# A change to a kernel

A Trainium2 kernel in raw Bass. Each change is traced through the code before it is run; then its result is given, and at the end why.

## The inputs

From the reference program:

~~~python
kernel_name = 'mk_seq_postln_d4_jaxref_r8_dfb3c9'
~~~

The reference program's inputs, by name, type and shape:

~~~text
L0_attn_x: float32 [8, 256, 128]
L0_attn_ln1_g: float32 [128]
L0_attn_ln1_b: float32 [128]
L0_attn_in_proj_w: float32 [256, 128]
L0_attn_conv_x_w: float32 [128, 1, 4]
L0_attn_conv_x_b: float32 [128]
L0_attn_conv_z_w: float32 [128, 1, 4]
L0_attn_conv_z_b: float32 [128]
L0_attn_x_proj_w: float32 [40, 128]
L0_attn_dt_proj_w: float32 [128, 8]
L0_attn_dt_proj_b: float32 [128]
L0_attn_A_log: float32 [128, 16]
L0_attn_Dp: float32 [128]
L0_attn_out_proj_w: float32 [128, 256]
L0_attn_ln2_g: float32 [128]
L0_attn_ln2_b: float32 [128]
L0_attn_mlp_w1: float32 [512, 128]
L0_attn_mlp_b1: float32 [512]
L0_attn_mlp_w2: float32 [128, 512]
L0_attn_mlp_b2: float32 [128]
L0_ffn_w_ln1: float32 [128]
L0_ffn_w_ln2: float32 [128]
L0_ffn_W_kvd: float32 [128, 32]
L0_ffn_W_qd: float32 [128, 32]
L0_ffn_W_ku: float32 [32, 64]
L0_ffn_W_qu: float32 [32, 64]
L0_ffn_W_vu: float32 [32, 128]
L0_ffn_W_ropeq: float32 [32, 64]
L0_ffn_W_ropek: float32 [128, 64]
L0_ffn_W_o: float32 [128, 128]
L0_ffn_Wg_s: float32 [128, 128]
L0_ffn_Wu_s: float32 [128, 128]
L0_ffn_Wd_s: float32 [128, 128]
L0_ffn_Wg_r: float32 [7, 128, 128]
L0_ffn_Wu_r: float32 [7, 128, 128]
L0_ffn_Wd_r: float32 [7, 128, 128]
L0_ffn_W_router: float32 [128, 7]
L0_ffn_routing_bias: float32 [7]
L1_attn_Wq: float32 [256, 128]
L1_attn_Wk: float32 [256, 128]
L1_attn_Wv: float32 [256, 128]
L1_attn_Wo: float32 [128, 256]
L1_ffn_w1: float32 [512, 128]
L1_ffn_b1: float32 [512]
L1_ffn_w2: float32 [128, 512]
L1_ffn_b2: float32 [128]
L2_attn_Wkqv: float32 [16, 128, 264]
L2_attn_bkqv: float32 [16, 264]
L2_attn_Wp: float32 [128, 128]
L2_attn_bp: float32 [128]
L2_ffn_router_w: float32 [8, 128]
L2_ffn_w1: float32 [8, 256, 128]
L2_ffn_b1: float32 [8, 256]
L2_ffn_w2: float32 [8, 128, 256]
L2_ffn_b2: float32 [8, 128]
L3_attn_W_attn: float32 [3072, 128]
L3_attn_b_attn: float32 [3072]
L3_attn_W_proj: float32 [128, 1024]
L3_attn_b_proj: float32 [128]
L3_ffn_gate_w: float32 [8, 128]
L3_ffn_wg: float32 [8, 128, 176]
L3_ffn_wu: float32 [8, 128, 176]
L3_ffn_wd: float32 [8, 176, 128]
L3_ffn_swg: float32 [128, 352]
L3_ffn_swu: float32 [128, 352]
L3_ffn_swd: float32 [352, 128]
~~~

## The kernel

This version passes the check below. Parts that the changes do not touch are left out, as marked.

~~~python
from contextlib import ExitStack
import numpy as np
import concourse.bass as bass
from concourse import mybir
F32 = mybir.dt.float32
BF16 = mybir.dt.bfloat16
ALU = mybir.AluOpType
ACT = mybir.ActivationFunctionType
AX = mybir.AxisListType
NB, T, D = 8, 256, 128
NC, NT = 4, 16
CH = 512
NEG = -1.0e30
OUTSIDE = -3.0e38
TAKEN = -3.3e38
BUDGET = 51 - 1
ROUNDS = (BUDGET + 7) // 8
WEIGHTS = [
# ... lines 19 to 27 left out
    [("wq", 1024), ("wk", 1024), ("wv", 1024), ("bq", 8), ("bk", 8), ("bv", 8), ("wp", 1024), ("bp", 128)],
    [("rt", 8), ("wg", 1792), ("wu", 1792), ("wd", 1792)],
]
WMAX = max(sum(n for _, n in w) for w in WEIGHTS) + 32
# ... lines 32 to 38 stand in the diff
LANES = 3
ROUTED = (1, 5, 7)
LANE = {0: 0, 1: 1, 2: 2, 3: 2}
PREP = -1
def places(entries):
    at, out = 0, {}
    for name, n in entries:
        out[name] = (at, n)
        at += n
# ... lines 48 to 78 stand in the diff
    "0.y": {"b": (1, 2, 1)}, "0.m": {"T": (3, 4, 1)}, "0.h": {"b": (0, 1, 1)},
    "0.o": {"b": (0, 1, 1)},
    "1.n": {"T": (0, 1, 1)}, "1.kq": {"b": (0, 1, 1), "c": (0, 1, 1)}, "1.v": {"b": (0, 1, 1)},
    "1.wo": {"b": (0, 1, 1)}, "1.m": {"T": (4, 5, 1)}, "1.rt": {"b": (0, 1, 1)}, "1.up": {"b": (0, 1, 1), "c": (0, 2, 1)},
# ... lines 83 to 100 left out
BEGIN = (2, 2)
THIRDS = {1: 5, 4: 5, 6: 4}
# ... lines 103 to 110 stand in the diff
for _b in range(2):
    HELD["2.o", 4 * _b] = [("O", 0, ("2.y", _b, 0), 4, 1), ("Q", 0, ("2.y", _b, 0), 4, 1)]
for _u in range(UNITS):
    HELD["1.sc", _u] = [(f"S{j}", 0, ("1.ex", 2 * _u + j // 2, 0), 1, 1) for j in range(4)]
# ... lines 115 to 130 left out
KINDS = sorted({k for e in EMITS.values() for k in e} | {"km_a", "km_v", "dA", "hc_v", "hc_g"})
def emits(name, n, g):
    if name == "0.hc":
        return {"hc_v" if g == "V" else "hc_g": (0, 1)}
# ... lines 135 to 145 stand in the diff
    return TILED.get((x.name, x.at), TILED.get(x.name, "F"))
def last_reader(i):
    return 4 * (i // 4) + 2 + i % 4 // 2
def stage_steps(s, c):
    out = []
    def add(name, n=0, *needs):
        out.append((name, n, needs))
# ... lines 153 to 183 left out
    if s == 0:
# ... lines 185 to 193 left out
        for q in range(16):
            by = "0.rb" if c == BEGIN[0] and q < BEGIN[1] else "0.rp"
            if by == "0.rb":
                if q == 0:
# ... lines 198 to 207 stand in the diff
            add("0.hc", q, ("0.st", q))
        for k in range(4):
# ... lines 210 to 327 left out
        self.i, self.free, self.full, self.done = i, free, full, done
# ... lines 329 to 331 left out
        self.parts, self.at = parts_of(name, n), 0
# ... lines 333 to 336 left out
        before = None
# ... lines 338 to 381 left out
    full, done, uses, close = [0] * 8, [0] * 8, {}, {}
    table, tiles = "e", "F"
# ... lines 384 to 416 left out
        more = 0.0
# ... lines 418 to 423 left out
        for role, last, fulls, gives in opened(x):
# ... lines 425 to 463 left out
    def wait_ge(self, sem, n):
        if n > self.seen.get(id(sem), 0):
            self.seen[id(sem)] = n
            self.e.wait_ge(sem, n)
# ... lines 468 to 473 left out
    def last(self):
        return self.sem, self.n
ROOM = 10912
def network(nc, x, ws, cf, cb, rep, rws, out):
    with ExitStack() as ctx:
# ... lines 479 to 482 left out
        order, uses = order_of_steps()
        counts = count_results(order)
        bank = [ctx.enter_context(nc.psum_tensor(f"bank{i}", [128, 512], F32)) for i in range(8)]
        full = [sem(f"full{i}") for i in range(8)]
        done = [sem(f"done{i}") for i in range(8)]
        has = {k: sem("has_" + k) for k in KINDS}
# ... lines 489 to 492 left out
        d_ew, d_er = [sem(f"d_ew{c}") for c in range(NC)], [sem(f"d_er{c}") for c in range(NC)]
# ... lines 494 to 497 left out
        W = [sb(f"W{i}", [128, (4520, WMAX + 1024)[i]], F32) for i in range(2)]
# ... lines 499 to 511 left out
        def cst(name, rows=128):
            a, n = cmap[name]
            return CF[0:rows, a:a + n]
# ... lines 515 to 517 left out
        def wt(s, name, lo=0, hi=128):
            a, n = wmaps[s][name]
            a += W_AT.get(s, 0)
            return W[W_IN[s]][lo:hi, a:a + n]
# ... lines 522 to 524 left out
        def st(c, at, n):
# ... lines 526 to 536 left out
        def ring0(c, q):
            return ar(c, 3640 + (q % STATES) * 512, 512)
# ... lines 539 to 545 stand in the diff
            i, lane = q % STATES, LANE[c]
            earlier = sum(LANE[k] == lane for k in range(c)) * len(range(i, 16, STATES))
            by_pe = lane == LANE[BEGIN[0]] and i < BEGIN[1]
            return d_rp[lane][i], 16 * (earlier + q // STATES + 1 - by_pe)
        def s1(c, k):
            return ar(c, k * 512, 512)
# ... lines 552 to 560 left out
        def tiles_of(s, c, g):
            px, k = pexp(s, c, g // 3), g % 3
            at = [j * 384 + 256 for j in range(4)] if k == 2 else [(2 * k + j) * 384 + i * 128 for j in range(2) for i in range(2)]
# ... lines 564 to 572 left out
        def yt(s, c):
            return s1(c, 8) if s == 1 else ar(c, 2080, 512)
        def hidden(s, c, n):
            k = n % HIDDEN[s]
            return ar(c, 6144 + k * 1024, 1024) if s == 5 else ar(c, (8736 if s == 1 else 8192) + k * 512, 512)
# ... lines 578 to 586 stand in the diff
        def spread(s, c):
            return d_er[c], 16 * {1: 1, 5: 2, 7: 6}[s]
# ... lines 589 to 598 left out
        def s3(c, k):
            return ar(c, k * 512, 512)
# ... lines 601 to 612 left out
        def head0(c, n):
            return ar(c, 5728 + n * 512, 512)
# ... lines 615 to 623 left out
        def u(role, name, c, n=0):
            return uses[role, name, c, n]
        def filled(x):
            return full[x.i], x.full
# ... lines 628 to 631 left out
        def after(kind, name, c, n=0, less=0):
            return has[kind], counts[kind, name, c, n] - less
# ... lines 634 to 653 left out
        def values(s, c, u, j, kt):
# ... lines 655 to 657 left out
            at = ((b * 2 + kt) * 4 + m) * 128 + 32 * j
            return vz(s, c)[:, at:at + 32]
        def values_in(s, c, t):
            v3 = vz(s, c)[:, t * 512:t * 512 + 544].rearrange("p (r x) -> p r x", x=136)[:, :, 0:128]
# ... lines 662 to 671 left out
        def _(e):
# ... lines 673 to 676 left out
            def load_w(s):
                n, at = ws[s].shape[1], W_AT.get(s, 0)
                e.dma_start(W[W_IN[s]][:, at:at + n], ws[s]).then_inc(d_w[s], 16)
# ... lines 680 to 694 left out
            for name, s, c, n, _ in order["D"]:
                if name == "0.wr":
                    on.wait_ge(*after("du", "0.du", c))
                    e.dma_start(rep[c], step0(c, 1)).then_inc(d_wr[c], 16)
                elif name == "0.rp":
                    g = group0(n)
                    on.wait_ge(d_wr[c], 16)
                    if n >= STATES:
                        y = uses["Y", "0.ac", c, 0]
                        on.wait_ge(full[y.i], y.full - 3 + (n - STATES) // 4)
                    e.dma_start(ring0(c, n), rep[c][8 * g:8 * g + 8, :].unsqueeze(0).to_broadcast([16, 8, 512])
# ... lines 706 to 716 stand in the diff
                                ).then_inc(d_er[c], 16)
                    if s == 7:
                        w2 = w.rearrange("(m i) t -> i m t", i=2)
                        for i in range(2):
                            e.dma_start(to[48 * i:48 * i + 48, 4096:6144].rearrange("p (m t) -> p m t", m=4),
                                        w2[i].unsqueeze(0).to_broadcast([48, 4, 512])).then_inc(d_er[c], 16)
                        ones = cf[0, cmap["one"][0]:cmap["one"][0] + 128]
                        e.dma_start(to[96:128, 4096:6144].rearrange("p (m t) -> p m t", m=16),
                                    ones.unsqueeze(0).unsqueeze(0).to_broadcast([32, 16, 128])).then_inc(d_er[c], 16)
# ... lines 726 to 733 left out
            e.wait_ge(d_out, 16 * NC)
        @block.tensor
        def _(e):
            on = Waits(e)
            def mm(o, lhsT, rhs, start=True, stop=True):
                return e.matmul(o, lhsT, rhs, start=start, stop=stop, skip_group_check=True)
# ... lines 740 to 758 left out
            for name, s, c, n, p in order["P"]:
# ... lines 760 to 783 left out
                elif name == "0.in":
                    b, ps = first(name, c, n)
                    on.wait_ge(*emptied(u("T", "0.n", c)))
                    on.wait_ge(*after("taps", "0.w", PREP))
# ... lines 788 to 800 left out
                elif name == "0.dt":
                    b, ps = first(name, c)
                    on.wait_ge(*emptied(u("b", "0.f", PREP)))
                    on.wait_ge(*emptied(u("b", "0.in", c, 0)))
                    mm(ps[:, :], wt(0, "dtw"), s0(c, 6)).then_inc(full[b.i], 1)
# ... lines 806 to 815 stand in the diff
                    b = uses["Y", "0.ac", c, 0]
# ... lines 817 to 824 left out
                elif name == "0.y":
                    b, ps = first(name, c)
                    on.wait_ge(*emptied(uses["Y", "0.ac", c, 0]))
                    on.wait_ge(*emptied(u("b", "0.in", c, 1)))
                    for j in range(4):
                        js = slice(j * 128, (j + 1) * 128)
# ... lines 831 to 837 left out
                elif name in ("0.o", "3.o"):
                    b, ps = first(name, c)
                    hid = [s0(c, 4 + k) if s == 0 else s3(c, k) for k in range(4)]
                    w2 = wt(0, "w2") if s == 0 else bw3[:, 512:1024]
# ... lines 842 to 860 left out
                elif name == "1.v":
# ... lines 862 to 865 left out
                    for j in range(4):
                        js = slice(j * 128, (j + 1) * 128)
                        ins = mm(ps[:, js], s1(c, 1)[:, js], wt(1, "wv"))
                    ins.then_inc(full[b.i], 1)
                elif name == "1.sc":
                    bb, m = unit_of(1, n)
                    t0 = bb * 256
# ... lines 873 to 885 left out
                elif name == "4.ex":
                    bb, m = unit_of(4, n // 2)
                    t0, k = bb * 256, cols_(4, c)
# ... lines 889 to 916 left out
                elif name in ("1.pv", "4.pv"):
                    bb, m = unit_of(s, n)
# ... lines 919 to 940 left out
                elif name == "1.wo":
                    b, ps = first(name, c)
                    on.wait_ge(*emptied(uses["Y", "1.pv", c, 0]))
                    for j in range(4):
                        js = slice(j * 128, (j + 1) * 128)
                        ins = mm(ps[:, js], yt(1, c)[:, js], wt(1, "wo"))
                    ins.then_inc(full[b.i], 1)
                elif name in ("1.rt", "5.r", "7.r"):
# ... lines 949 to 952 left out
                    for j in range(4):
                        ins = mm(ps[:, j * 8:j * 8 + 8], xt[:, j * 128:(j + 1) * 128], wt(s, "rt"))
                    ins.then_inc(full[b.i], 1)
                elif name in ("1.wt", "5.wt", "7.wt"):
# ... lines 957 to 965 stand in the diff
                        mm(ps[:, :], wt(s, w)[:, n * 128:(n + 1) * 128], xt).then_inc(full[b.i], 1)
                elif name in ("1.dn", "5.dn", "7.dn"):
                    o, h = uses["out", name, c, 0], hidden(s, c, n)
                    on.wait_ge(*free(o))
                    if n < SHARED[s]:
                        on.wait_ge(*emptied(u("c", f"{s}.up", c, n)))
                    else:
                        on.wait_ge(*after("gw", f"{s}.gw", c, n))
                    for j in range(4):
                        for f in range(1 + (s == 5)):
                            k = n * 2 + f if s == 5 else n
                            ins = mm(bank[o.i][:, j * 128:(j + 1) * 128], h[:, f * 512 + j * 128:f * 512 + (j + 1) * 128],
                                     wt(s, "w2" if s == 5 else "wd")[:, k * 128:(k + 1) * 128], n + j + f == 0, n == BLOCKS[s] - 1)
                    ins.then_inc(full[o.i], 1)
                elif name == "5.bb":
                    o = uses["out", "5.dn", c, 0]
# ... lines 982 to 988 stand in the diff
                    b, ps = first(name, c, n)
# ... lines 990 to 997 left out
                elif name == "2.h":
                    bb, x, two = n // 2, n % 2, [u(k, name, c, n) for k in "SR"]
                    for b in two:
                        on.wait_ge(*free(b))
                    for j in range(2):
                        on.wait_ge(*emptied(u("T", "2.u", c, 2 * bb + j)))
                    t0 = bb * 256
# ... lines 1005 to 1010 left out
                elif name == "2.o":
                    bb, h = n // 4, n % 4
# ... lines 1013 to 1030 left out
                elif name == "2.z":
# ... lines 1032 to 1034 left out
                    for j in range(4):
                        for h in range(2):
                            t0 = (j * 2 + h) * 128
# ... lines 1038 to 1078 left out
                elif name == "4.r":
                    b, ps = first(name, c)
                    on.wait_ge(*emptied(u("b", "4.a", PREP)))
# ... lines 1082 to 1084 left out
                elif name == "4.qk":
                    b, ps = first(name, c, n)
                    h = n % 4 * 4 + n // 4
                    on.wait_ge(*emptied(u("b", "4.g", PREP, n % 4)))
                    mm(ps[:, :], wt(4, "wq")[:, h * 128:(h + 1) * 128], cols_(4, c)).then_inc(full[b.i], 1)
                elif name == "4.w":
                    b, ps = first(name, c)
                    on.wait_ge(*emptied(uses["Y", "4.pv", c, 0]))
                    for j in range(4):
                        js = slice(j * 128, (j + 1) * 128)
                        ins = mm(ps[:, js], yt(4, c)[:, js], wt(4, "wp"))
                    ins.then_inc(full[b.i], 1)
                elif name == "5.up":
                    for b, ps, f in ((*first(name, c, n), 0), (*second(name, c, n), 1)):
                        at = (n * 2 + f) * 128
                        mm(ps[:, :], wt(5, "w1")[:, at:at + 128], cols_(5, c)).then_inc(full[b.i], 1)
# ... lines 1101 to 1103 left out
                elif name == "6.s" and p == 0:
                    b = u("S", name, c, n)
                    on.wait_ge(*free(b))
# ... lines 1107 to 1114 stand in the diff
                    on.wait_ge(*emptied(u("S", name, c, n)))
                    S, ps = sc6(c, n, 0), bank[b2.i]
                    mm(ps[:, 0:128], cst("low"), S[:, 0:128])
                    mm(ps[:, 128:384], cst("low"), S[:, 128:384], True, False)
                    mm(ps[:, 128:256], cst("one")[:, 0:128], S[:, 0:128], False, True).then_inc(full[b2.i], 1)
                elif name == "6.qk":
                    bb, m = unit_of(6, n)
# ... lines 1122 to 1126 left out
                elif name == "6.v":
                    b, ps = first(name, c, n)
                    bb, m = unit_of(6, n)
# ... lines 1130 to 1134 left out
                elif name == "6.o":
                    o = uses["out", "6.o", c, 0]
                    bb, m = unit_of(6, n)
                    if n == 0:
                        on.wait_ge(*free(o))
                    on.wait_ge(*emptied(u("Y", "6.pv", c, n)))
# ... lines 1141 to 1148 left out
        def _(e):
# ... lines 1150 to 1159 left out
            def evict(b, o, a):
                on.wait_ge(*filled(b))
                act(o, a, ACT.Copy).then_inc(done[b.i], 1)
# ... lines 1163 to 1172 left out
            for name, s, c, n, p in order["A"]:
# ... lines 1174 to 1275 left out
                elif name in ("1.ex", "4.ex", "6.ex"):
# ... lines 1277 to 1288 left out
                    ins.then_inc(has["ex"], 1)
# ... lines 1290 to 1294 left out
                elif name in ("1.tr", "4.tr", "6.tr"):
                    b = u("T", name, c, n)
                    if n >= THIRDS[s]:
                        on.wait_ge(*summed(s, c, (n - THIRDS[s]) // 3))
# ... lines 1299 to 1309 stand in the diff
                        on.wait_ge(*shared_out(s, c, n - HIDDEN[s]))
                    on.wait_ge(*filled(b))
# ... lines 1312 to 1327 left out
                elif name == "2.z":
                    for h in range(2):
                        b = u("TR"[h], name, c)
                        on.wait_ge(*filled(uses["Q", "2.o", c, 4]))
# ... lines 1332 to 1335 left out
                elif name == "3.h":
                    b = u("b", name, c, n)
                    on.wait_ge(*filled(b))
                    act(s3(c, n), bank[b.i][:, :], ACT.Gelu, bias=wt(3, "b1")[:, n:n + 1]).then_inc(done[b.i], 1)
# ... lines 1340 to 1342 left out
                elif name == "4.qk":
                    b, h = u("b", name, c, n), n % 4 * 4 + n // 4
                    if n >= 5:
                        on.wait_ge(*filled(u("S1", "4.ex", c, last_reader(n - 5))))
                    on.wait_ge(*emptied(u("b", "4.a", PREP)))
                    on.wait_ge(*filled(b))
# ... lines 1349 to 1355 stand in the diff
                        b = u("bc"[f], name, c, n)
                        if n >= HIDDEN[5]:
# ... lines 1358 to 1361 left out
                elif name == "6.p" and n == 1:
                    b = u("b", name, c, n)
                    on.wait_ge(*filled(b))
                    act(head0(c, 1), bank[b.i][:, :], ACT.Identity, bias=wt(6, "bk")[:, 0:1]).then_inc(done[b.i], 1)
                elif name == "6.qk":
                    b, m = u("c", name, c, n), unit_of(6, n)[1]
                    if n >= 2:
                        on.wait_ge(*filled(u("S1", "6.ex", c, 2 * n - 3)))
# ... lines 1370 to 1381 left out
        def _(e):
            on, own = Waits(e), Own(v_own)
            def tt(o, a, b, op):
                return e.tensor_tensor(o, a, b, op)
            def ts(o, a, s1_, s2_, op0, op1=None):
                return e.tensor_scalar(o, a, s1_, s2_, op0, op1) if op1 is not None else e.tensor_scalar(o, a, s1_, None, op0)
            def stt(o, a, s, b, op0, op1):
                return e.scalar_tensor_tensor(out=o, in0=a, scalar=s, in1=b, op0=op0, op1=op1)
            def reduce(o, a, op, negate=False):
                return e.tensor_reduce(o, a, AX.X, op, negate=negate)
# ... lines 1392 to 1400 left out
            def layer_norm(c, src, negate=True):
# ... lines 1402 to 1407 left out
                ts(st(c, 32, 4).rearrange("p (j t) -> p j t", t=1), mv[:, :, 1:2], 1e-5, None, ALU.add).then_inc(has["ve"], 1)
            def rms_norm(c, src):
# ... lines 1410 to 1415 left out
                tt(st(c, 32, 4).rearrange("p (j t) -> p j t", t=1), q3, mv[:, :, 1:2], ALU.add).then_inc(has["ve"], 1)
            def rms_inverse(name, c):
# ... lines 1418 to 1420 left out
                e.reciprocal(st(c, 52, 4), st(c, 48, 4)).then_inc(has["inv"], 1)
            def layer_apply(name, c, s, src, o):
                on.wait_ge(*after("rstd", name, c, s))
                for j in range(4):
                    js = slice(j * 128, (j + 1) * 128)
                    ins = ts(o[:, js], src[:, js], st(c, 24 + 2 * j, 1), st(c, 40 + j, 1), ALU.subtract, ALU.mult)
                return ins
            def v3(a):
# ... lines 1429 to 1448 stand in the diff
            on.wait_ge(d_c, 16)
            begun = set()
            for name, s, c, n, p in order["V"]:
# ... lines 1452 to 1506 left out
                elif name == "0.dr":
                    ex, dd = s0(c, 13), s0(c, 15)
# ... lines 1509 to 1578 left out
                elif name in ("1.ex", "4.ex", "6.ex"):
                    unit, h = n // 2, n % 2
                    bb, m = unit_of(s, unit)
# ... lines 1582 to 1625 left out
                elif name == "1.wo":
# ... lines 1627 to 1629 left out
                    tt(s1(c, 3), bank[b.i][:, :], rows(1, c), ALU.add).then_inc(done[b.i], 1)
                elif name == "1.m" and p == 0:
                    on.wait_ge(*emptied(u("b", "1.wo", c)))
                    rms_norm(c, s1(c, 3))
                elif name == "1.m":
                    b = u("T", name, c)
                    on.wait_ge(*filled(b))
# ... lines 1637 to 1659 stand in the diff
                    on.wait_ge(*emptied(b))
                    on.wait_ge(*filled(b2))
                    tt(h, bank[b2.i][:, :], h, ALU.mult).then_inc(done[b2.i], 1)
                elif name in ("1.e", "5.e", "7.e"):
# ... lines 1664 to 1666 left out
                    tt(to, bank[o.i][:, :], res, ALU.add).then_inc(done[o.i], 1)
# ... lines 1668 to 1672 left out
                elif name == "2.r" and p == 0:
                    sq, sm = wk2(c, n)[:, 1024:1536], wk2(c, n)[:, 1536:1568]
                    on.wait_ge(*after("sq", name, c, n))
                    reduce(sm[:, 0:8], sq.rearrange("p (h d) -> p h d", d=64), ALU.add).then_inc(has["ss"], 1)
                elif name == "2.r":
                    sm = wk2(c, n)[:, 1536:1568]
# ... lines 1679 to 1682 left out
                    e.reciprocal(v2(c)[:, n * 4:(n + 1) * 4, 64:65], norms2(c, n)[:, 4:8].unsqueeze(2)).then_inc(has["sn"], 1)
# ... lines 1684 to 1737 left out
                elif name == "4.a" and p == 0:
                    tt(pre[:, 16:32], wt(4, "bq"), wt(4, "bk"), ALU.mult).then_inc(has["qb"], 1)
                elif name == "4.a":
                    b = u("b", name, c)
                    on.wait_ge(*filled(b))
                    ts(pre[:, 32:80], bank[b.i][:, 0:48], SCALE4, None, ALU.mult).then_inc(done[b.i], 1)
                elif name == "4.r":
                    b = u("b", name, c)
                    on.wait_ge(*emptied(u("b", "4.a", PREP)))
                    on.wait_ge(*filled(b))
                    tt(row4(c).rearrange("p (i h) -> p i h", i=4), bank[b.i][:, 0:64].rearrange("p (i h) -> p i h", i=4),
                       pre[:, 64:80].unsqueeze(1).to_broadcast([128, 4, 16]), ALU.add).then_inc(done[b.i], 1)
                elif name == "4.qk":
                    b, h = u("b", name, c, n), n % 4 * 4 + n // 4
                    if n >= 5:
                        on.wait_ge(*filled(u("S1", "4.ex", c, last_reader(n - 5))))
                    on.wait_ge(*emptied(u("b", "4.a", PREP)))
                    on.wait_ge(*filled(b))
                    ts(q4(c, n), bank[b.i][:, :], SCALE4, pre[:, 32 + h:33 + h], ALU.mult, ALU.add).then_inc(done[b.i], 1)
                elif name == "4.w":
                    b = u("b", name, c)
                    on.wait_ge(*filled(b))
                    on.wait_ge(*after("x4", "4.x", c))
# ... lines 1761 to 1814 stand in the diff
                    stt(sc6(c, n, 0), bank[b.i][:, 0:384], 0.0, cst("relum"), ALU.max, ALU.mult).then_inc(done[b.i], 1)
                elif name == "6.s":
                    b2 = u("C", name, c, n)
                    on.wait_ge(*filled(b2))
                    stt(sc6(c, n, 1), bank[b2.i][:, 0:384], -1.0, cst("outm"), ALU.mult, ALU.add).then_inc(done[b2.i], 1)
                elif name == "6.m":
                    r, bb = n // 2, n % 2
                    R, N, m8 = sc6(c, bb, 0), sc6(c, bb, 1), sc6(c, bb, 2, 16)
                    src, k = N if r == 0 else R, BUDGET - 8 * r
                    if r == 0:
                        on.wait_ge(*emptied(u("C", "6.s", c, bb)))
# ... lines 1826 to 1836 left out
                elif name == "6.b":
                    R, N = sc6(c, n, 0), sc6(c, n, 1)
# ... lines 1839 to 1841 left out
                    tt(R, R, N, ALU.add).then_inc(has["bias"], 1)
# ... lines 1843 to 1900 left out
                    e.tensor_tensor(h, h, w, ALU.mult).then_inc(has["gw"], 1)
# ... lines 1902 to 1960 left out
def wide(a, rows=128):
    out = np.zeros((128, a.shape[1]), np.float32)
    out[0:a.shape[0]] = a
    return out
# ... lines 1965 to 1968 left out
def row(a, k=1):
    return wide(np.tile(a.reshape(1, -1), (1, k)))
def lay_out(i):
    g = lambda p: (lambda n: np.asarray(i[p + n]))
    out = []
    L = g("L0_attn_")
# ... lines 1975 to 1982 left out
    L = g("L0_ffn_")
    def heads(a, at, rot=False):
# ... lines 1985 to 2001 left out
    out.append({"ln1": cols(L("w_ln1")), "ln2": cols(L("w_ln2")),
# ... lines 2003 to 2005 left out
                "rb": np.tile(np.append(L("routing_bias"), np.float32(0.0)).reshape(1, 8), (128, 4)),
                "wg": cat(L("Wg_r"), L("Wg_s")), "wu": cat(L("Wu_r"), L("Wu_s")), "wd": cat(L("Wd_r"), L("Wd_s"))})
    L = g("L1_attn_")
    out.append({"wqkv": np.concatenate([L("Wq").T, L("Wk").T, L("Wv").T], 1), "wo": fold(L("Wo").T, 2)})
    L = g("L1_ffn_")
    out.append({"w1": fold(L("w1"), 4), "w2": L("w2"), "b1": cols(L("b1")), "b2": row(L("b2"))})
    L = g("L2_attn_")
    W, B = L("Wkqv"), L("bkqv")
    flat_ = lambda a: a.transpose(1, 0, 2).reshape(128, -1)
    turn = lambda a: a.transpose(2, 0, 1).reshape(128, -1)
    out.append({"wk": turn(W[:, :, 0:128]), "wq": turn(W[:, :, 128:256]), "wv": flat_(W[:, :, 256:264]),
                "bk": B[:, 0:128].T, "bq": B[:, 128:256].T, "bv": cols(B[:, 256:264]), "wp": L("Wp"),
# ... lines 2018 to 2024 stand in the diff
                "bk": cols(B[1024:2048]), "bv": cols(B[2048:3072]), "wp": fold(L("W_proj").T, 8),
                "bp": row(L("b_proj"))})
    L = g("L3_ffn_")
    def up(a, sh):
# ... lines 2029 to 2040 left out
        packed.append(np.ascontiguousarray(np.concatenate([d[n] for n, _ in entries], 1)))
    return packed
def constants():
# ... lines 2044 to 2056 left out
    relum = np.concatenate([(q < p) & (q != 0), (q != 0) & (p >= 0), q < p], 1).astype(np.float32)
    outm = np.concatenate([(q > p), np.zeros((128, 128), bool), q > p], 1).astype(np.float32) * np.float32(OUTSIDE)
    outm[outm == 0] = 0.0
    offd = np.concatenate([(q != p), np.ones((128, 128), bool), q != p], 1).astype(np.float32) * np.float32(NEG)
    d = {"ident": f(np.eye(128)), "cosk": cos, "sink": sin, "cosq": cos * sc, "sinq": sin * sc, "low": low,
         "stm": np.concatenate([tri, np.ones((128, 128), np.float32), tri], 1), "relum": relum,
# ... lines 2063 to 2069 stand in the diff
    cb = np.concatenate([b[n] for n, _ in CONSTB], 1).astype(np.float32)
    cb = (np.ascontiguousarray(cb).view(np.uint32) >> 16).astype(np.uint16)
    return cf, cb
def kernel(**inputs):
# ... lines 2074 to 2086 left out
    rws = nc.dram_tensor("rws", (len(ROUTED) * NC, 8, CH), F32).ap()
# ... lines 2088 to 2090 left out
~~~

## The check

Each version is built for the chip and then run in the instruction-level simulator with its race detector on. The run must end, and the outputs must be finite and agree with the reference within bounds. A version can fail by a data race, a semaphore race, a deadlock, NaN or inf, wrong values, a read of memory that it has not written, or a refusal by the build. The simulator fills memory that was never written with NaN and refuses most reads of bytes that still belong to an earlier tile.

## Change 1, to the kernel above

~~~diff
--- before.py
+++ after.py
@@ -32,7 +32,7 @@
 W_AT = {3: WMAX - 1160, 2: WMAX}
 W_IN = {0: 0, 4: 0, 6: 0, 1: 1, 2: 1, 3: 1, 5: 1, 7: 1}
 CONSTS = [("ident", 128), ("mhalf", 20), ("one", 128), ("rows8", 128), ("cosk", 256), ("sink", 256), ("cosq", 256), ("sinq", 256), ("low", 128),
-          ("stm", 384), ("relum", 384), ("outm", 384), ("offd", 384), ("hm", 4)]
+          ("stm", 384), ("relum", 384), ("outm", 384), ("offd", 384), ("hm", 4), ("half", 1)]
 FIRST = 148
 FIRST0 = 1816
 CONSTB = [("mask", 384)]
@@ -48,31 +48,31 @@
     return out, at
 PARTS = {
     "0.a": "V.16 A.10 V.08", "0.n": "V1.43 G1.02 V1.12 P.46 A.70", "0.rb": "P.87", "0.in": "P3.43 A.67", "0.w": "V1.16",
-    "0.bc": "P1.73 A1.12", "0.wr": "D1.3", "0.rp": "D1.5", "0.da": ("P.89 A.74", "A.70", "A.70", "A.70"),
+    "0.bc": "P1.73 A1.12", "0.wr": "D1.3", "0.rp": "D1.5", "0.da": ("P.87 A.74", "A.70"),
     "0.dt": "P.87 A2.35 V.43", "0.ln": "A.63", "0.dr": "V2.25", "0.du": "V1.40", "0.f": "P.25 A.28", "0.st": "V1.33", "0.hc": "V.72|G1.30", "0.db": "G1.27", "0.ac": "P.88",
     "0.y": "V.68 P1.80 V.62", "0.m": "V1.68 G1.25 A1.62 P.45 A.74", "0.h": "P.87 A.65", "0.o": "P3.59 V.70",
     "0.e": "V1.72 G1.65 V.85 A1.61", "1.r": "A1.61", "1.n": "P.45 A.63", "1.vz": "G1.83", "1.kq": "P1.73 V1.31 G1.20", "1.v": "P.91 A.72",
     "1.km": ("A1.28", "V.96"), "1.sc": "P.67", "1.ex": "V1.13 A1.77", "1.nm": "V.13 G1.61", "1.tr": "P.45 A.55|V.64",
     "1.pv": "P.67", "1.y": "A.57|V.66", "1.wo": "P.91 V.66", "1.m": "V1.60 G1.05 V.35 A1.24 P.45 V1.32",
-    "1.rt": "P.82 V.17 A.20 V3.30", "1.up": "P1.73 A.56 V.64", "1.wt": "P.42 A.56", "1.gw": "G1.30", "1.e": "V.64",
+    "1.rt": "P.82 V.17 A.20 V3.30", "1.up": "P1.73 A.56 V.64", "1.wt": "P.13 A.24", "1.gw": "G1.30", "1.e": "V.64",
     "1.dn": "P.90", "2.t": "P1.31 A1.52 V.71", "2.u": "P.45 A.55", "2.r": "G1.08 V.68 G1.64 V.62 G.62",
     "2.h": "P.67 V1.06", "2.o": "P.68", "2.y": "V1.50", "2.z": "P.88 A1.0 P1.80 V.67", "3.p": "V4.40 G2.60 P.46 A.55",
     "3.h": "P.87 A.64", "3.o": "P3.58 V.69", "4.vz": "G1.77", "4.a": "V.09 P12.35 V.21", "0.b": "P.27 A.28",
     "3.b": "P.27 A.28", "4.b": "P.5 A.25", "6.b2": "P2.05 A.26", "1.a": "P1.0 V.25 A.62", "0.x": "G2.60", "3.x": "G1.28",
     "4.x": "G1.28", "6.x": "G1.27", "4.g": "P.90 A.55", "4.r": "P.81 V.20", "load": "D14.0", "4.v": "P.90 V.85",
     "4.qk": "P.87 A.66|V.70", "4.ex": "P1.31 V1.14 G.45 A1.77", "4.nm": "V.13 G1.61", "4.tr": "P.45 A.55|V.64", "4.pv": "P.67",
-    "4.y": "A.57|V.66", "4.w": "P.91 V.69", "5.r": "P.82 V1.40 A.22 V2.45", "5.wt": "P.42 A.55", "5.bb": "P.9",
+    "4.y": "A.57|V.66", "4.w": "P.91 V.69", "5.r": "P.82 V1.40 A.22 V2.45", "5.wt": "P.13 A.24", "5.bb": "P.9",
     "5.gw": "G2.36", "5.e": "V.67", "5.up": "P1.73 A1.27", "5.dn": "P1.80", "6.p": ("P.87 V.74", "P.87 A.66"),
     "6.s": "P.66 V.55 P.88 V.54", "6.a": "V.07", "6.m": "V1.33", "6.b": "V1.49", "6.qk": "P1.73 V.66 A.81",
     "6.v": "P.87 A.57|V.66", "6.ex": "P.66 V1.16 A1.77", "6.nm": "V.13 G1.61", "6.tr": "P.45 A.55|V.64",
     "6.pv": "P1.31 A.56|V.66", "6.o": "P.90", "6.e": "V.69", "7.r": "P.82 V.83 A.21 V4.00", "7.up": "P1.73 A.58 V.66",
-    "7.wt": "P.42 A.59", "7.gw": "G1.28", "7.dn": "P.90", "7.e": "V.64", "ew": "D2.0", "er": "D9.0",
+    "7.wt": "P.13 A.24", "7.gw": "G1.28", "7.dn": "P.90", "7.e": "V.64", "ew": "D2.0", "er": "D9.0",
     "f": "V1.70 G1.29 A1.61 P.45 A.57|V.66", "g": "V1.42 G1.02 V1.07",
 }
 TABLE = {"0.a": "e", "0.in": "s", "0.dt": "e", "0.ln": "n", "0.da": "e", "0.h": "g", "1.ex": "e", "1.rt": "e", "1.up": "s", "2.t": "e", "3.h": "g",
          "4.ex": "e", "5.r": "e", "5.up": "g", "6.ex": "e", "7.r": "e", "7.up": "s"}
 TILED = {"0.da": "r", "0.rb": "r", "1.sc": "r", "5.bb": "r", "0.f": "r", "0.b": "r", "3.b": "r", "1.a": "r", "0.ac": "c", "1.pv": "c", "4.pv": "c",
-         "1.wt": "c", "5.wt": "c", "7.wt": "c", "2.h": "q", "6.ex": "q", ("6.s", 0): "q", "6.pv": "d"}
+         "2.h": "q", "6.ex": "q", "6.pv": "d"}
 HOP = {"P": 0.25, "A": 0.15, "V": 0.15, "G": 0.15, "D": 2.0}
 OPENS = {
     "0.n": {"T": (3, 4, 1)}, "0.in": {"b": (0, 1, 1)}, "0.bc": {"b": (0, 1, 1), "c": (0, 1, 1)}, "0.dt": {"b": (0, 1, 1)}, "0.f": {"b": (0, 1, 1)},
@@ -103,8 +103,9 @@
 HELD = {("0.ac", 0): [("Y", 0, ("0.y", 0, 0), 4, 1)], ("1.pv", 0): [("Y", 0, ("1.y", 0, 0), 8, 1)],
         ("4.pv", 0): [("Y", 0, ("4.y", 0, 0), 8, 1)], ("6.o", 0): [("out", 0, ("6.e", 0, 0), 8, 1)]}
 BLOCKS, SHARED, HIDDEN = {1: 8, 5: 8, 7: 14}, {1: 1, 5: 0, 7: 2}, {1: 4, 5: 4, 7: 5}
-for _q in range(0, 16, 4):
-    HELD["0.da", _q] = [("ABCD"[_k], 0, ("0.st", _q + _k, 0), 1, 1) for _k in range(4)]
+for _q in range(16):
+    if _q % 2 == 0:
+        HELD["0.da", _q] = [("A", 0, ("0.st", _q, 0), 1, 1), ("B", 0, ("0.st", _q + 1, 0), 1, 1)]
 HELD["0.rb", 0] = [("bc"[_q], 0, ("0.st", _q, 0), 1, 1) for _q in range(BEGIN[1])]
 for _s in BLOCKS:
     HELD[f"{_s}.dn", 0] = [("out", 0, (f"{_s}.e", 0, 0), BLOCKS[_s] + (_s == 5), 1)]
@@ -135,11 +136,11 @@
     if name == "1.km":
         return {"km_v": (0, 1)} if n else {"km_a": (0, 1)}
     if name == "0.da":
-        return {"dA": (n % 4 == 0, 1)}
+        return {"dA": (1 - n % 2, 1)}
     return EMITS.get(name, {})
 def parts_of(name, n):
     t = PARTS[name]
-    t = t[n % len(t)] if isinstance(t, tuple) else t
+    t = t[n % 2] if isinstance(t, tuple) else t
     both = [x.split("|") for x in t.split()]
     return [("".join(y[0] for y in x), float(x[0][1:]), float(x[-1][1:])) for x in both]
 def tiled(x):
@@ -198,10 +199,10 @@
                     add(by, 0, ("0.du", 0))
             else:
                 add(by, q, ("0.wr", 0), *([("0.ac", (q - STATES) // 4)] if q >= STATES else []))
-            if q % 4:
+            if q % 2:
                 add("0.da", q, ("0.da", q - 1))
             else:
-                add("0.da", q, ("0.du", 0), ("0.a", 0, PREP), *([("0.st", q - 3)] if q >= 4 else []))
+                add("0.da", q, ("0.du", 0), ("0.a", 0, PREP), *([("0.st", q - 2)] if q >= 2 else []))
             if by == "0.rp":
                 add("0.db", q, (by, q), ("0.bc", 0))
             add("0.st", q, ("0.da", q), ("0.db", q) if by == "0.rp" else (by, 0), ("0.bc", 0), *([("0.st", q - 1)] if q else []))
@@ -539,7 +540,7 @@
         def group0(q):
             return q % 4 * 4 + q // 4
         def decays0(c, q):
-            return uses["ABCD"[q % 4], "0.da", c, q - q % 4]
+            return uses["AB"[q % 2], "0.da", c, q - q % 2]
         def by_pe(c, q):
             return c == BEGIN[0] and q < BEGIN[1]
         def repeated(c, q):
@@ -578,9 +579,11 @@
         def shares_at(s, c):
             return ar(c, 4608 if s == 1 else 2048, (BLOCKS[s] - SHARED[s]) * 512)
         def turned(s, c):
-            return (s1(c, 0) if s == 1 else s3(c, 2))[0:8, :]
+            return (s1(c, 0) if s == 1 else s3(c, 2))[:, 0:128]
+        def slot(s, c, k):
+            return router(s, c).rearrange("p (j x) -> p j x", x=32)[:, :, 8 * k:8 * k + 8]
         def router(s, c):
-            return (s1(c, 7) if s == 1 else s3(c, 0))[:, 32:64]
+            return (s1(c, 7) if s == 1 else s3(c, 0))[:, 0:128]
         def shared_out(s, c, n):
             o = uses["out", f"{s}.dn", c, 0]
             return full[o.i], o.full - (BLOCKS[s] - 1 + (s == 5)) + n
@@ -706,11 +709,13 @@
                                 ).then_inc(repeated(c, n)[0], 16)
                 elif name == "ew":
                     on.wait_ge(*emptied(u("T", f"{s}.wt", c)))
-                    e.dma_start(rws[ROUTED.index(s) * NC + c], turned(s, c)).then_inc(d_ew[c], 16)
+                    for j in range(4):
+                        e.dma_start(rws[ROUTED.index(s) * NC + c][:, j * 128:(j + 1) * 128], turned(s, c)[32 * j:32 * j + 8, :]
+                                    ).then_inc(d_ew[c], 16)
                 elif name == "er":
                     E = 7 if s == 1 else 8
                     w, to = rws[ROUTED.index(s) * NC + c], shares_at(s, c)
-                    on.wait_ge(d_ew[c], 16 * (ROUTED.index(s) + 1))
+                    on.wait_ge(d_ew[c], 64 * (ROUTED.index(s) + 1))
                     if s == 1:
                         on.wait_ge(*filled(u("b", "1.rt", c)))
                     e.dma_start(to[:, 0:E * 512], w[0:E, :].rearrange("e t -> (e t)").unsqueeze(0).to_broadcast([128, E * 512])
@@ -806,10 +811,10 @@
                 elif name in ("0.rb", "0.da"):
                     on.wait_ge(d_late, 16)
                     on.wait_ge(*after("du", "0.du", c))
-                    some = [uses[k, name, c, n] for k in ("ABCD" if name == "0.da" else "bc")]
-                    for b in some:
+                    two = [uses["AB"[k] if name == "0.da" else "bc"[k], name, c, n] for k in range(2)]
+                    for b in two:
                         on.wait_ge(*free(b))
-                    for k, b in enumerate(some):
+                    for k, b in enumerate(two):
                         r, w = slice(32 * (n % 4 + k), 32 * (n % 4 + k) + 32), n // 4 * 128
                         mm(bank[b.i][:, :], wt(0, "sel")[r, w:w + 128], step0(c, 0 if name == "0.da" else 1)[r, :]).then_inc(full[b.i], 1)
                 elif name == "0.ac":
@@ -957,9 +962,7 @@
                     b = u("T", name, c)
                     on.wait_ge(*free(b))
                     on.wait_ge(*after("rt_w", "1.rt" if s == 1 else f"{s}.r", c))
-                    for j in range(4):
-                        ins = e.transpose(bank[b.i][0:8, j * 128:(j + 1) * 128], router(s, c)[:, j * 8:(j + 1) * 8], cst("ident"))
-                    ins.then_inc(full[b.i], 1)
+                    e.transpose(bank[b.i][:, 0:128], router(s, c), cst("ident")).then_inc(full[b.i], 1)
                 elif name in ("1.up", "7.up"):
                     xt = s1(c, 5) if s == 1 else cols_(s, c)
                     for (b, ps), w in ((first(name, c, n), "wg"), (second(name, c, n), "wu")):
@@ -982,7 +985,8 @@
                     on.wait_ge(*emptied(u("T", "5.wt", c)))
                     for j in range(4):
                         js = slice(j * 128, (j + 1) * 128)
-                        ins = mm(bank[o.i][:, js], turned(5, c)[:, js], wt(5, "b2", 0, 8), False, True)
+                        r = slice(32 * j, 32 * j + 8)
+                        ins = mm(bank[o.i][:, js], turned(5, c)[r, :], wt(5, "b2", 32 * j, 32 * j + 8), False, True)
                     ins.then_inc(full[o.i], 1)
                 elif name == "2.t":
                     lhs = cols_(2, c)[:, n * 128:(n + 1) * 128]
@@ -1107,8 +1111,8 @@
                     on.wait_ge(*emptied(u("b", "6.p", c, 0)))
                     on.wait_ge(*emptied(u("b", "6.p", c, 1)))
                     q0, k0, t0, ps = head0(c, 0), head0(c, 1), n * 256, bank[b.i]
-                    mm(ps[:, 0:128], q0[0:64, t0:t0 + 128], k0[0:64, t0:t0 + 128])
-                    mm(ps[:, 128:384], q0[0:64, t0 + 128:t0 + 256], k0[0:64, t0:t0 + 256]).then_inc(full[b.i], 1)
+                    mm(ps[:, 0:128], q0[:, t0:t0 + 128], k0[:, t0:t0 + 128])
+                    mm(ps[:, 128:384], q0[:, t0 + 128:t0 + 256], k0[:, t0:t0 + 256]).then_inc(full[b.i], 1)
                 elif name == "6.s":
                     b2 = u("C", name, c, n)
                     on.wait_ge(*free(b2))
@@ -1299,11 +1303,11 @@
                     evict(b, third(s, c, n), bank[b.i][:, :])
                 elif name == "1.rt":
                     on.wait_ge(*emptied(u("b", name, c)))
-                    lg = s1(c, 7)[:, 0:32]
+                    lg = slot(1, c, 2)
                     act(lg, lg, ACT.Exp, scale=-1.0).then_inc(has["rt_a"], 1)
                 elif name in ("1.wt", "5.wt", "7.wt"):
                     b = u("T", name, c)
-                    evict(b, turned(s, c), bank[b.i][0:8, :])
+                    evict(b, turned(s, c), bank[b.i][:, 0:128])
                 elif name in ("1.up", "7.up"):
                     b = u("b", name, c, n)
                     if n >= HIDDEN[s]:
@@ -1349,7 +1353,7 @@
                     act(q4(c, n), bank[b.i][:, :], ACT.Identity, bias=pre[:, 32 + h:33 + h], scale=SCALE4).then_inc(done[b.i], 1)
                 elif name in ("5.r", "7.r"):
                     on.wait_ge(*after("rt_v", name, c))
-                    at = s3(c, 0)[:, 32:72] if name == "5.r" else s3(c, 0)[:, 0:32]
+                    at = router(5, c).rearrange("p (j x) -> p j x", x=32)[:, :, 0:16] if name == "5.r" else slot(7, c, 1)
                     act(at, at, ACT.Exp).then_inc(has["rt_a"], 1)
                 elif name == "5.up":
                     for f in range(2):
@@ -1429,20 +1433,19 @@
                 return a.rearrange("p (j e) -> p j e", j=4)
             def largest(vals, m8):
                 for j in range(4):
-                    own(e.max(m8[:, j * 8:j * 8 + 8], vals[:, j * 8:j * 8 + 8]))
+                    own(e.max(m8[:, j, :], vals[:, j, :]))
                 on.wait_ge(*own.last())
             def take_two(o, vals, m8):
-                own(e.memset(v3(m8)[:, :, 2:8], TAKEN))
+                own(e.memset(m8[:, :, 2:8], TAKEN))
                 on.wait_ge(*own.last())
                 for j in range(4):
-                    js = slice(j * 8, j * 8 + 8)
-                    own(e.match_replace(o[:, js], m8[:, js], vals[:, js], TAKEN))
+                    own(e.match_replace(o[:, j, :], m8[:, j, :], vals[:, j, :], TAKEN))
             def scaled(vals, sums, parts):
                 own(reduce(sums[:, 0:4], parts, ALU.add))
                 on.wait_ge(*own.last())
                 own(e.reciprocal(sums[:, 4:8], sums[:, 0:4]))
                 on.wait_ge(*own.last())
-                own(tt(v3(vals), v3(vals), sums[:, 4:8].unsqueeze(2).to_broadcast([128, 4, 8]), ALU.mult))
+                own(tt(vals, vals, sums[:, 4:8].unsqueeze(2).to_broadcast([128, 4, 8]), ALU.mult))
             def kept(o, marked, vals):
                 on.wait_ge(*own.last())
                 return stt(o, marked, TAKEN, vals, ALU.is_equal, ALU.mult)
@@ -1637,23 +1640,22 @@
                     ts(s1(c, 5), bank[b.i][:, :], wt(1, "ln2"), None, ALU.mult).then_inc(done[b.i], 1)
                     own(tt(s1(c, 6), s1(c, 3), rows(1, c), ALU.add))
                 elif name == "1.rt" and p == 0:
-                    b, lg = u("b", name, c), s1(c, 7)[:, 0:32]
-                    on.wait_ge(*filled(b))
-                    tt(lg, bank[b.i][:, 0:32], wt(1, "rb"), ALU.add).then_inc(done[b.i], 1)
+                    b = u("b", name, c)
+                    on.wait_ge(*filled(b))
+                    tt(slot(1, c, 2), v3(bank[b.i][:, 0:32]), v3(wt(1, "rb")), ALU.add).then_inc(done[b.i], 1)
                 elif name == "1.rt":
-                    sm = s1(c, 7)
-                    lg, wt_, pr, m8, mk = (sm[:, k:k + 32] for k in (0, 32, 64, 96, 128))
+                    wt_, pr, lg, m8 = (slot(1, c, k) for k in range(4))
                     on.wait_ge(*after("rt_a", name, c))
                     own(ts(lg, lg, 1.0, None, ALU.add))
                     on.wait_ge(*own.last())
                     own(e.reciprocal(pr, lg))
                     on.wait_ge(*own.last())
-                    own(e.memset(v3(pr)[:, :, 7:8], -1.0))
+                    own(e.memset(pr[:, :, 7:8], -1.0))
                     on.wait_ge(*own.last())
                     largest(pr, m8)
-                    take_two(mk, pr, m8)
-                    scaled(pr, sm[:, 160:168], v3(m8)[:, :, 0:2])
-                    kept(wt_, mk, pr).then_inc(has["rt_w"], 1)
+                    take_two(lg, pr, m8)
+                    scaled(pr, s1(c, 7)[:, 128:136], m8[:, :, 0:2])
+                    kept(wt_, lg, pr).then_inc(has["rt_w"], 1)
                 elif name in ("1.up", "7.up"):
                     b, b2 = u("b", name, c, n), u("c", name, c, n)
                     h = hidden(s, c, n)
@@ -1761,54 +1763,52 @@
                     tt(ar(c, 2720, 512), bank[b.i][:, :], rows(4, c), ALU.add).then_inc(done[b.i], 1)
                     on.wait_ge(*emptied(b))
                 elif name == "5.r" and p == 0:
-                    b, sm = u("b", name, c), s3(c, 0)
-                    lg, wt_ = sm[:, 0:32], sm[:, 32:64]
-                    on.wait_ge(*filled(b))
-                    e.tensor_copy(lg, bank[b.i][:, 0:32]).then_inc(done[b.i], 1)
+                    b = u("b", name, c)
+                    wt_, e8, lg, m8 = (slot(5, c, k) for k in range(4))
+                    on.wait_ge(*filled(b))
+                    e.tensor_copy(lg, v3(bank[b.i][:, 0:32])).then_inc(done[b.i], 1)
                     on.wait_ge(*emptied(b))
                     on.wait_ge(*own.last())
-                    m8 = sm[:, 96:128]
                     largest(lg, m8)
-                    top = v3(m8)[:, :, 0:1]
-                    own(tt(v3(wt_), v3(lg), top.to_broadcast([128, 4, 8]), ALU.subtract))
-                    tt(sm[:, 64:72].rearrange("p (j e) -> p j e", j=4), v3(m8)[:, :, 0:2], top.to_broadcast([128, 4, 2]), ALU.subtract
-                       ).then_inc(has["rt_v"], 1)
+                    top = m8[:, :, 0:1].to_broadcast([128, 4, 8])
+                    own(tt(wt_, lg, top, ALU.subtract))
+                    tt(e8, m8, top, ALU.subtract).then_inc(has["rt_v"], 1)
                 elif name == "5.r":
-                    sm = s3(c, 0)
-                    lg, wt_, m8, mk = sm[:, 0:32], sm[:, 32:64], sm[:, 96:128], sm[:, 128:160]
-                    take_two(mk, lg, m8)
+                    wt_, e8, lg, m8 = (slot(5, c, k) for k in range(4))
+                    on.wait_ge(*after("rt_v", name, c))
+                    take_two(lg, lg, m8)
                     on.wait_ge(*after("rt_a", name, c))
-                    scaled(wt_, sm[:, 160:168], sm[:, 64:72].rearrange("p (j e) -> p j e", j=4))
-                    kept(wt_, mk, wt_).then_inc(has["rt_w"], 1)
+                    scaled(wt_, s3(c, 0)[:, 128:136], e8[:, :, 0:2])
+                    kept(wt_, lg, wt_).then_inc(has["rt_w"], 1)
                 elif name == "7.r" and p == 0:
-                    b, sm = u("b", name, c), s3(c, 0)
-                    lg, wt_ = sm[:, 0:32], sm[:, 32:64]
-                    on.wait_ge(*filled(b))
-                    e.tensor_copy(lg, bank[b.i][:, 0:32]).then_inc(done[b.i], 1)
+                    b, top = u("b", name, c), s3(c, 0)[:, 128:132]
+                    wt_, pr, lg, m8 = (slot(7, c, k) for k in range(4))
+                    on.wait_ge(*filled(b))
+                    e.tensor_copy(lg, v3(bank[b.i][:, 0:32])).then_inc(done[b.i], 1)
                     on.wait_ge(*emptied(b))
                     on.wait_ge(*own.last())
-                    own(reduce(sm[:, 128:132], v3(lg), ALU.max))
-                    on.wait_ge(*own.last())
-                    tt(v3(lg), v3(lg), sm[:, 128:132].unsqueeze(2).to_broadcast([128, 4, 8]), ALU.subtract).then_inc(has["rt_v"], 1)
+                    own(reduce(top, lg, ALU.max))
+                    on.wait_ge(*own.last())
+                    tt(pr, lg, top.unsqueeze(2).to_broadcast([128, 4, 8]), ALU.subtract).then_inc(has["rt_v"], 1)
                 elif name == "7.r":
-                    sm = s3(c, 0)
-                    lg, wt_, m8, mk = sm[:, 0:32], sm[:, 32:64], sm[:, 96:128], sm[:, 128:160]
+                    sm = s3(c, 0)[:, 136:152]
+                    wt_, pr, lg, m8 = (slot(7, c, k) for k in range(4))
                     on.wait_ge(*after("rt_a", name, c))
-                    scaled(lg, sm[:, 160:168], v3(lg))
-                    on.wait_ge(*own.last())
-                    largest(lg, m8)
-                    own(reduce(sm[:, 168:172], v3(m8)[:, :, 0:2], ALU.add))
-                    take_two(mk, lg, m8)
-                    own(ts(sm[:, 168:172], sm[:, 168:172], 1e-20, None, ALU.add))
-                    on.wait_ge(*own.last())
-                    own(e.reciprocal(sm[:, 172:176], sm[:, 168:172]))
-                    on.wait_ge(*own.last())
-                    own(tt(v3(lg), v3(lg), sm[:, 172:176].unsqueeze(2).to_broadcast([128, 4, 8]), ALU.mult))
-                    kept(wt_, mk, lg).then_inc(has["rt_w"], 1)
+                    scaled(pr, sm[:, 0:8], pr)
+                    on.wait_ge(*own.last())
+                    largest(pr, m8)
+                    own(reduce(sm[:, 8:12], m8[:, :, 0:2], ALU.add))
+                    take_two(lg, pr, m8)
+                    own(ts(sm[:, 8:12], sm[:, 8:12], 1e-20, None, ALU.add))
+                    on.wait_ge(*own.last())
+                    own(e.reciprocal(sm[:, 12:16], sm[:, 8:12]))
+                    on.wait_ge(*own.last())
+                    own(tt(pr, pr, sm[:, 12:16].unsqueeze(2).to_broadcast([128, 4, 8]), ALU.mult))
+                    kept(wt_, lg, pr).then_inc(has["rt_w"], 1)
                 elif name == "6.p" and n == 0:
                     b = u("b", name, c, n)
                     on.wait_ge(*filled(b))
-                    ts(head0(c, 0), bank[b.i][:, :], wt(6, "bq")[:, 0:1], 0.125, ALU.add, ALU.mult).then_inc(done[b.i], 1)
+                    ts(head0(c, 0), bank[b.i][:, :], wt(6, "bq")[:, 0:1], cst("half"), ALU.add, ALU.mult).then_inc(done[b.i], 1)
                 elif name == "6.s" and p == 0:
                     b = u("S", name, c, n)
                     on.wait_ge(*filled(b))
@@ -2018,7 +2018,7 @@
                 "bp": row(L("bp"))})
     L = g("L2_ffn_")
     out.append({"rt": L("router_w").T, "w1": L("w1").transpose(2, 0, 1).reshape(128, -1), "b1": cols(L("b1")),
-                "w2": L("w2").reshape(8, 128, 2, 128).transpose(3, 0, 2, 1).reshape(128, -1), "b2": wide(L("b2"))})
+                "w2": L("w2").reshape(8, 128, 2, 128).transpose(3, 0, 2, 1).reshape(128, -1), "b2": np.tile(wide(L("b2"))[0:32], (4, 1))})
     L = g("L3_attn_")
     W, B = L("W_attn").T, L("b_attn")
     out.append({"wq": W[:, 0:1024], "wk": W[:, 1024:2048], "wv": W[:, 2048:3072], "bq": cols(B[0:1024]),
@@ -2063,7 +2063,7 @@
          "outm": outm, "offd": offd,
          "mhalf": f(np.array([[-0.5] * 8 + [0.5] * 8 + [-1.0] * 4])), "one": np.ones((128, 128), np.float32),
          "rows8": np.concatenate([(q[:, 0:32] == 8 * k + p % 8) for k in range(4)], 1).astype(np.float32),
-         "hm": (p // 8 % 4 == np.arange(4)[None, :]).astype(np.float32)}
+         "hm": (p // 8 % 4 == np.arange(4)[None, :]).astype(np.float32), "half": (p < 64) * np.float32(0.125)}
     cf = np.concatenate([d[n] for n, _ in CONSTS], 1).astype(np.float32)
     m = np.where(q > p, NEG, 0.0)
     b = {"mask": np.concatenate([m, 0 * m, m], 1)}
~~~

### Trace

1. The hunks in order.
- `CONSTS` gains `("half", 1)`; `constants()` fills it with `(p < 64) * 0.125`.
- `PARTS` costs change; `TILED` drops `1.wt`, `5.wt`, `7.wt`, `("6.s", 0)` and keeps `"5.bb": "r"`.
- `0.da` goes from four banks `ABCD` to two, `AB`: `HELD`, `emits` (`dA`), `parts_of`, step needs, `decays0`, the PE loop.
- `turned` becomes `[:, 0:128]` on 128 partitions; `router` becomes columns 0:128; new `slot(s, c, k)` picks 8 columns out of each 32.
- `ew` becomes four DMAs on `d_ew[c]`; `er` waits for `64 *` instead of `16 *`.
- `.wt` becomes one transpose into `bank[:, 0:128]`, evicted whole.
- `5.bb` reads `turned(5, c)[32j:32j+8, :]` and `b2` rows `32j:32j+8`; the host tiles `b2` four times.
- `6.s` contracts over 128 rows instead of 64; `6.p` scales by `cst("half")`.
- Router code in `1.rt`, `5.r`, `7.r` and the helpers moves to 3-D slots.

2. `0.da` row slices. The step exists on PE for even q. q=0: k=0,1 give rows 0:32, 32:64, w=0. q=2: rows 64:96, 96:128, w=0. q=6: the same rows, w=128. q=14: rows 64:96, 96:128, w=384. The old code gave state q the rows `32*(q%4)` and columns `q//4*128`; these agree. The two row tiles write banks A and B, which are different banks. `decays0(c, 3)` gives `uses["B", "0.da", c, 2]`, which `HELD["0.da", 2]` defines. `parts_of` gives "P A" for even n and "A" for odd n, and `emits` gives part 1 for even and part 0 for odd, the ACT part both times. `t[n % 2]` is right for the other tuples (`1.km`, `6.p`), which have two entries. Bank reuse is guarded by `on.wait_ge(*free(b))`. The ACT side of `0.da` and `0.st` are left out.

3. Router layout: is all of `router(s, c)` written before the transpose reads its 128 columns? For s=1: slot 2 by `tt(slot(1, c, 2), ...)`, slot 1 by `reciprocal(pr, lg)`, slot 3 by `largest`, slot 0 by `kept`. For s=5: slot 2 by the copy, slot 3 by `largest`, slot 0 by `tt(wt_, ...)`, slot 1 by `tt(e8, m8, top)`. For s=7: slot 2, slot 1 (`pr`), slot 3, slot 0 (`kept`). All four slots are written, and the values are finite (`TAKEN` is -3.3e38, inside fp32). The transpose waits on `after("rt_w", ...)`, raised by `kept`, which itself follows `on.wait_ge(*own.last())`. No unwritten column reaches the PE.

4. `5.r` second part. `take_two` memsets `m8[:, :, 2:8]`, which `tt(e8, m8, top)` now reads in full; the new `on.wait_ge(*after("rt_v", name, c))` orders the two. `match_replace` overwrites `lg` in place, which `own(tt(wt_, lg, top))` read earlier on the in-order DVE queue, before the `rt_v` instruction. ACT's Exp works on columns 0:16 of each 32 (slots 0 and 1), while `take_two` touches slots 2 and 3: disjoint bytes. Exp inputs are at most 0. Sums go to columns 128:136, outside the router block.

5. `1.rt` and `7.r`. `take_two(lg, pr, m8)` writes `lg`, last read by `reciprocal` (s=1) or the subtract (s=7), both behind `own.last()` or `rt_a` waits. In `7.r`, `top` is 128:132 and `sm` is 136:152, with no overlap. The arithmetic matches the old sequence with `pr` in place of `lg`.

6. `ew`/`er`. After the transpose, partition 32j+e holds expert e's weight for the tokens of tile j. DMA j copies partitions 32j:32j+8 to `rws[...][:, j*128:(j+1)*128]`, which rebuilds the `[8, 512]` layout. Each stage adds 4×16 = 64, so the waits are 64, 128, 192. Could a later stage's increments fill an earlier count? `er` of a stage waits on the same SP stream before the next stage's `ew` issues, so each wait is a full total. This closes.

7. `6.s`. `q0` rows 64:128 become (x + bq)·0 = 0. `k0` rows 64:128 are written by `act(head0(c, 1), bank[:, :], ...)` on all partitions and are finite, so the extra rows add zero. Both pointer scalars of the `ts` are fp32 and start at partition 0. `cst("half")` lies past `FIRST = 148`, in the later-loaded part of the constants; the V stream reads `cst("relum")` from the same part, and the wait that covers it is in lines left out. The type of `p` in `constants()` is also left out; `hm` uses it as a column, so `half` is `[128, 1]`.

8. `5.bb`, values. j=0: lhsT rows 0:8, rhs rows 0:8, output `bank[o.i][:, 0:128]`. j=1: rows 32:40, columns 128:256. j=3: rows 96:104, columns 384:512. `np.tile(wide(b2)[0:32], (4, 1))` places `b2` at rows 0, 32, 64, 96, so lhsT and rhs start on the same legal partition. The products are right.

9. `5.bb`, banks. Do the four matmuls share a bank from different row tiles? Before, all four used `turned(5, c)[0:8]` and `wt(5, "b2", 0, 8)`: one row tile. Now the start partitions are 0, 32, 64, 96. The Trainium skill, "TensorE: Matmul & The Clock Gate", states that the row position follows the operands' start partition and that matmuls in distinct row groups run concurrently. All four outputs are `bank[o.i][:, js]`: one bank, all 128 partitions, so every quadrant is shared. The loop holds no wait; only the last matmul carries `.then_inc(full[o.i], 1)`. The Trainium skill, "PSUM — Partial Sum Buffer", states that different row tiles may not access one bank at the same time, that software has to synchronise them, and that such writes raised the collision error at four or more fp32 columns; here each writes 128. Disjoint columns do not help, since the collision goes by bank and quadrant. `0.da` in step 2 avoids this by giving each row tile its own bank; `5.bb` does not. This is a PSUM bank conflict between unsynchronised row tiles, present for every chunk c.

10. Space and legality. The constants grow by one column. The new transpose is fp32 128×128 into 128 PSUM columns. `max` and `match_replace` still see `[128, 8]` operands. No printed line gives the build a reason to refuse.

11. Weighing. The `0.da` rework, the router slots, `d_ew` counts and the `half` mask close on printed lines. A changed schedule could expose an aliasing race in lines left out, which is only possible. The fault that holds on every schedule is step 9: four back-to-back matmuls from row tiles 0, 32, 64, 96 into `bank[o.i]` with no semaphore between them. The forecast is a failure by PSUM bank conflict at the first `5.bb`.

Verdict before the run: it fails with a data race (chance of passing: 27 in 100).

### Result

The version failed with a data race.

~~~text
PsumBankConflict: PSUM bank conflict (core 0): PE WRITE(bank1) and the earlier PE WRITE(bank1) both use PSUM bank 1, partitions 0-31, and nothing orders them: the earlier instruction is PE instruction #3022 and engine PE is only synchronized with PE instructions through #3005. PSUM collision: two Tensor Engine matmuls from different row tiles (stationary operands at SBUF partitions 0 and 32, tiling mode 32x128) write the same PSUM bank quadrant (partitions 0-127 and 0-127) without ordering. The PE array runs different row tiles of one tiling mode concurrently; on trn2 this is NRT error 1004 (PSUM_COLLISION) at 4 or more fp32 columns per matmul and silently wrong sums at 1-2 columns.
Prior Instruction I-4488 :  PE Matmult out=[dt.float32@bank1_set:[[512, 128], [1, 128]]] in=[dt.float32@W1_set+4120:[[6440, 8], [1, 128]], dt.float32@arena_set+1024:[[32736, 8], [1, 128]]] start_tensor_calc=False stop_tensor_calc=True tile_size=(32, 128) tile_position=(0, 0) 
Current Instruction I-4489 :  PE Matmult out=[dt.float32@bank1_set+128:[[512, 128], [1, 128]]] in=[dt.float32@W1_set+210200:[[6440, 8], [1, 128]], dt.float32@arena_set+1048576:[[32736, 8], [1, 128]]] start_tensor_calc=False stop_tensor_calc=True tile_size=(32, 128) tile_position=(32, 0) 
~~~

## Trying a fix

Step 9 found this fault. I-4488 and I-4489 are `5.bb` at j=0 and j=1: outputs `bank1_set` and `+128`, tile positions (0, 0) and (32, 0). A repair can supply completion order between successive row tiles; a dedicated PE semaphore does so and leaves the counts of `full[o.i]` unchanged.

~~~diff
--- before.py
+++ after.py
@@ -487,4 +487,5 @@
         full = [sem(f"full{i}") for i in range(8)]
         done = [sem(f"done{i}") for i in range(8)]
+        p_own = sem("p_own")
         has = {k: sem("has_" + k) for k in KINDS}
         v_own, g_own, g_zero = sem("v_own"), sem("g_own"), sem("g_zero")
@@ -740,5 +741,5 @@
         @block.tensor
         def _(e):
-            on = Waits(e)
+            on, own = Waits(e), Own(p_own)
             def mm(o, lhsT, rhs, start=True, stop=True):
                 return e.matmul(o, lhsT, rhs, start=start, stop=stop, skip_group_check=True)
@@ -987,5 +988,9 @@
                         js = slice(j * 128, (j + 1) * 128)
                         r = slice(32 * j, 32 * j + 8)
+                        if j:
+                            on.wait_ge(*own.last())
                         ins = mm(bank[o.i][:, js], turned(5, c)[r, :], wt(5, "b2", 32 * j, 32 * j + 8), False, True)
+                        if j < 3:
+                            own(ins)
                     ins.then_inc(full[o.i], 1)
                 elif name == "2.t":
~~~

Each of the matmuls j=1 to 3 waits for its predecessor's completion, so no two row tiles of `5.bb` overlap. The last one still gives the single increment of `full[o.i]`, and `p_own` gains three per chunk. The risks are one more semaphore, the left-out body of `Own`, likely the same helper as on the V stream, and a later fault in stages 6 or 7 that the stop hid. A pass is more likely than not. Chance of passing: 80 in 100.

The patched version passed the check.

The patched version passed the check, so the waits cure the bank conflict in `5.bb`; it was not run on a chip. The patch keeps the single transpose and the four copies of `b2`. It gives up the overlap of the four row tiles and takes one more semaphore. Giving each row tile its own bank would also keep them apart, but not by itself: `5.bb` adds onto the sums of `5.dn` in `bank[o.i]` with `start=False`, so the products would then have to be added in another way. The body of `Own` is left out, and the try said so with "likely".

## Why change 1 failed

The rule, from the message and the Trainium skill's "PSUM — Partial Sum Buffer": different row tiles of one tiling mode must not write one bank quadrant unsynchronised, even in disjoint columns. The original loop had no wait either, but all operands started at partition 0, one row tile, and queue order was enough.

A chip would be harmed: both sources give error 1004 from four fp32 columns, and each matmul writes 128 (not run).

The trace in hindsight. Step 9 decided it: it set the start partitions 0, 32, 64, 96 against the single `bank[o.i]` and found no wait in the loop. Step 11 went too far in saying that the `0.da` rework, the `d_ew` counts and the `half` mask close on printed lines.

Three steps rested on left-out lines. Step 2 did not see the ACT side of `0.da` or `0.st`. Step 6 assumed that a stage's `er` precedes the next stage's `ew` in `order["D"]`. Step 7 inferred the meaning of `FIRST` and the wait covering `cst("half")`.

The message reports only the `5.bb` pair. The patched version keeps the two-bank `0.da`, the router slots, the `d_ew` counts and the `half` mask as the change wrote them, and it passed, so the check found no second fault in them. The trace named none either.

To carry over. When a change moves matmul operands to different start partitions (0, 32, 64, 96), check whether any two matmuls from different row tiles of one tiling mode, with no completion order between them, write the same PSUM bank and quadrant. They need a semaphore wait or an explicit drain between them, operands that start at one partition (one row tile), or outputs that share no bank quadrant, for example in separate banks; disjoint columns are not enough.
